# A change to a kernel

A Trainium2 kernel in raw Bass. Each change is traced through the code before it is run; then its result is given, and at the end why.

## The inputs

The reference program's inputs, by name, type and shape:

~~~text
L0_attn_x: float32 [2, 2048, 256]
L0_attn_Wq1: float32 [256, 256]
L0_attn_Wq2: float32 [256, 256]
L0_attn_Wk1: float32 [256, 256]
L0_attn_Wk2: float32 [256, 256]
L0_attn_Wv: float32 [256, 512]
L0_attn_Wo: float32 [512, 256]
L0_attn_lq1: float32 [16, 16]
L0_attn_lk1: float32 [16, 16]
L0_attn_lq2: float32 [16, 16]
L0_attn_lk2: float32 [16, 16]
L0_ffn_w1_w: float32 [1024, 256]
L0_ffn_w1_s: float32 [1024]
L0_ffn_w2_w: float32 [1024, 256]
L0_ffn_w2_s: float32 [1024]
L0_ffn_h1_w: float32 [1024, 1024]
L0_ffn_h1_s: float32 [1024]
L0_ffn_h2_w: float32 [1024, 1024]
L0_ffn_h2_s: float32 [1024]
L0_ffn_w3_w: float32 [256, 1024]
L0_ffn_w3_s: float32 [256]
~~~

## The kernel

This version passes the check below. Parts that the changes do not touch are left out, as marked.

~~~python
import math
from contextlib import ExitStack
import concourse.bass as bass
from concourse import mybir
F32 = mybir.dt.float32
F32R = mybir.dt.float32r
BF16 = mybir.dt.bfloat16
I32 = mybir.dt.int32
ACT = mybir.ActivationFunctionType
ALU = mybir.AluOpType
AXIS = mybir.AxisListType
BATCH, SEQ, EMBED = 2, 2048, 256
HEADS, HEAD_DIM = 16, 16
VALUE_DIM = 2 * HEAD_DIM
HIDDEN = 1024
TOKENS = BATCH * SEQ
PARTS = 128
TILE = 512
SUBS = TILE // PARTS
TILES = TOKENS // TILE
BLOCKS = TOKENS // PARTS
EC = EMBED // PARTS
# ... lines 23 to 34 left out
HALF_ROWS = 64
ONES_ROW = 32
KINDS = ("q1", "q2", "k1", "k2")
CHUNK = HIDDEN
FFN_CHUNKS = {"w1t": (0, 2), "w2t": (2, 4), "h1t": (4, 12), "h2t": (12, 20), "w3t": (20, 22)}
CHUNKS = 22
EARLY_CHUNKS = 7
LAYERS = 2 * HC
SAFE_BOUND = 30.0
BOUND_MARGIN = 1.02
def ffn_views(whole):
    views = {name: whole[:, a:b, :] for name, (a, b) in FFN_CHUNKS.items()}
    views["w3t"] = views["w3t"].rearrange("p a (c e) -> p (a c) e", e=EMBED)
    return views
def layer_kernel(nc, x, xt, wqk, wv, wo, lq1, lk1, lq2, lk2, ffn, scales, s3, out):
    qk_raw = nc.dram_tensor("qk_raw", (2, EMBED, 2, TOKENS), F32, kind="Internal").ap()
    values = nc.dram_tensor("values", (HEADS, PARTS, BLOCKS, VALUE_DIM), F32, kind="Internal").ap()
    shift = nc.dram_tensor("shift", (SHIFT_ROWS, HEADS, 2, TOKENS), F32, kind="Internal").ap()
    ones = nc.dram_tensor("ones", (HALF_ROWS - SCORE_ROWS, TOKENS), F32, kind="Internal").ap()
    diffs = nc.dram_tensor("diffs", (BLOCKS, PARTS, HEADS, VALUE_DIM), F32, kind="Internal").ap()
    with ExitStack() as ctx:
        def sb(name, shape, dt=F32):
            return ctx.enter_context(nc.sbuf_tensor(name, shape, dt))
# ... lines 58 to 64 stand in the diff
        )
        for n, name in enumerate(("s1", "s2", "hs1", "hs2")):
            keep[name] = keep["scales"][:, n, :]
        finish = ctx.enter_context(Room(nc, "finish"))
        sems, finish_credits = finish_sems(finish)
        max_sems, max_credits = maximum_sems(finish)
        attn_sems, attn_credits = attention_sems(finish)
        with ExitStack() as weights:
            whole = weights.enter_context(nc.sbuf_tensor("ffn_r", [PARTS, CHUNKS, CHUNK], F32R))
            rounded = ffn_views(whole)
            early = early_buffers(nc)
            with Room(nc, "heads") as room:
                heads = first_head_buffers(room)
                project_phase(nc, keep, whole, heads, xt, wqk, wv, (lq1, lk1, lq2, lk2), ffn, (scales, s3),
                              qk_raw, values, shift, ones, finish_credits + max_credits + attn_credits)
                more_head_buffers(room, heads)
                maximum_phase(nc, keep, max_sems, heads, qk_raw, shift, ones)
                attention_phase(nc, keep, attn_sems, heads, early, qk_raw, shift, ones, values, ffn, whole, x, wo, diffs)
            finish_phase(nc, keep, sems, "split", True, rounded, early, attn_sems["stored"], x, wo, diffs, out)
        whole_w = sb("ffn_f", [PARTS, CHUNKS, CHUNK])
        load_weights_phase(nc, keep, ffn, whole_w)
        finish_phase(nc, keep, sems, "full", False, ffn_views(whole_w), None, attn_sems["stored"], x, wo, diffs, out)
class Room:
    def __init__(self, nc, phase):
        self.nc, self.phase, self.ctx = nc, phase, ExitStack()
    def __enter__(self):
        return self
    def __exit__(self, *a):
        return self.ctx.__exit__(*a)
    def sb(self, name, shape, dt=F32):
        return self.ctx.enter_context(self.nc.sbuf_tensor(f"{self.phase}_{name}", shape, dt))
    def twins(self, name, shape):
        with self.nc.sbuf_tensor(f"{self.phase}_{name}_raw", shape, F32) as raw:
            pass
        return raw, self.sb(name, shape, F32R)
    def ps(self, name, shape):
        return self.ctx.enter_context(self.nc.psum_tensor(f"{self.phase}_{name}", shape, F32))
    def sem(self, name):
# ... lines 103 to 108 stand in the diff
def project_phase(nc, keep, rounded, heads, xt_in, wqk_in, wv_in, lam_in, ffn, ffn_s, qk_raw, values, shift, ones, later_credits):
    scales, s3 = ffn_s
    M_TILES = len(KINDS) * EC
    BANKS = 4
    COPIES = 6
    STAGES = 2
    PASSES = [(0, 0), (1, 0), (0, 1)]
    LAST = TILES - 1
    q0, k0, v0, spare = heads["q_raw"][0], heads["k_raw"][0], heads["v"][0], heads["spare"]
    with Room(nc, "proj") as room:
        wqk_raw, wqk_low = room.twins("wqk_low", [PARTS, len(KINDS), EC, EMBED])
        wqk = [room.sb("wqk_high", [PARTS, len(KINDS), EC, EMBED], F32R), wqk_low]
        wv_raw, wv_low = room.twins("wv_low", [PARTS, EC * HEADS, VALUE_DIM])
        wv = [room.sb("wv_high", [PARTS, EC * HEADS, VALUE_DIM], F32R), wv_low]
        wv_mean = room.sb("wv_mean", [PARTS, EC * HEADS])
        lam_sb = spare[:, :, :].bitcast(F32).rearrange("p n (m c) -> p (n m) c", m=2)
        lam_sum = room.sb("lam_sum", [PARTS, 2, HEADS])
        lam_exp = room.sb("lam_exp", [PARTS, 2, HEADS])
        row_sums = room.sb("row_sums", [PARTS, 2, 2])
        xt_twins = [room.twins(f"xt{u}_low", [PARTS, EC, TILE]) for u in range(2)]
        xt_raw = [raw for raw, _ in xt_twins]
        xt = [[room.sb(f"xt{u}_high", [PARTS, EC, TILE], F32R), low] for u, (_, low) in enumerate(xt_twins)]
        copies = [room.sb(f"copies{n}", [PARTS, TILE]) for n in range(COPIES)]
        biggest = room.sb("biggest", [PARTS, 2, M_TILES // 2, TILES])
        big_col = room.sb("big_col", [PARTS, 2])
        big_all = room.sb("big_all", [PARTS, 2])
        v_sb = [room.sb(f"v{u}", [PARTS, HEADS, SUBS, VALUE_DIM]) for u in range(2)]
        stage = [room.sb(f"stage{n}", [PARTS, CHUNK]) for n in range(STAGES)]
        ident = keep["ident"]
        qk_ps = [room.ps(f"qk_ps{n}", [PARTS, TILE]) for n in range(BANKS)]
        v_ps = [room.ps(f"v_ps{s}", [PARTS, HEADS, VALUE_DIM]) for s in range(SUBS)]
        wqk_loaded = [room.sem(f"wqk_loaded{n}") for n in range(len(KINDS))]
        wv_loaded = room.sem("wv_loaded")
        lam_loaded = room.sem("lam_loaded")
# ... lines 143 to 148 stand in the diff
        preset_stored = room.sem("preset_stored")
        rows_set = room.sem("rows_set")
        ones_done = room.sem("ones_done")
        row_vec = room.sem("row_vec")
        wqk_high_done = room.sem("wqk_high_done")
        wqk_ready = room.sem("wqk_ready")
        wv_centred = room.sem("wv_centred")
        wv_high_done = room.sem("wv_high_done")
        wv_ready = room.sem("wv_ready")
        lam_ready = room.sem("lam_ready")
        exp_done = room.sem("exp_done")
        lam_done = room.sem("lam_done")
        xt_high = room.sem("xt_high")
        xt_ready = room.sem("xt_ready")
        w_rounded = room.sem("w_rounded")
        compared = room.sem("compared")
        qk_projected = room.sem("qk_projected")
        qk_copied = room.sem("qk_copied")
        qk_measured = room.sem("qk_measured")
        copy_stored = [room.sem(f"copy_stored{n}") for n in range(COPIES)]
        v_projected = room.sem("v_projected")
        v_copied = room.sem("v_copied")
        v0_copied = room.sem("v0_copied")
        v_stored = [room.sem(f"v_stored{u}") for u in range(2)]
# ... lines 173 to 177 left out
        def value_tile(t, m):
            s = m - (M_TILES - SUBS) if t == 0 else m
# ... lines 180 to 188 left out
        def _(sp):
# ... lines 190 to 205 left out
            for t in range(TILES):
                for m in range(M_TILES):
                    n = M_TILES * t + m
                    kind, c = divmod(m, EC)
                    if m == 1 and 1 <= t < LAST:
                        sp.wait_ge(qk_projected, M_TILES * t)
                        sp.wait_ge(v_projected, SUBS * t)
                        load_x(t + 1)
                    sp.wait_ge(qk_copied, n + 1)
# ... lines 215 to 231 left out
            for u in range(2):
                sp.wait_ge(v_stored[u], 16 * (TILES // 2))
            for n in range(M_TILES * TILES, M_TILES * TILES + COPIES):
                sp.wait_ge(copy_stored[n % COPIES], copy_free(n))
        @block.gpsimd
        def _(pool):
            for a, value in enumerate((1.0, 0.0)):
                pool.memset(v_sb[a][:, 0:HEADS // 2, :, :], value).then_inc(preset_set, 1)
            pool.memset(ident[:, :], 0.0).then_inc(ident_done, 1)
            pool.wait_ge(ident_done, 1)
            pool.affine_select(out=ident[:, :], in_=ident[:, :], compare_op=ALU.not_equal, fill=1.0, base=0,
# ... lines 243 to 254 left out
            for t in range(TILES):
# ... lines 256 to 260 left out
        def _(act):
# ... lines 262 to 273 left out
            for t in range(TILES):
                for m in range(M_TILES):
                    n = M_TILES * t + m
# ... lines 277 to 280 left out
                    nc.scalar.copy(copies[n % COPIES][:, :], qk_ps[n % BANKS][:, :]).then_inc(qk_copied, 1)
# ... lines 282 to 295 left out
                    if (t, m) == (0, M_TILES - 1):
# ... lines 297 to 299 left out
        def _(dve):
            def low_x(t):
                dve.wait_ge(xt_high, t + 1)
                nc.vector.tensor_tensor(xt[t % 2][1][:, :, :], xt_raw[t % 2][:, :, :], xt[t % 2][0][:, :, :].bitcast(F32), ALU.subtract).then_inc(xt_ready, 1)
            def low_w(n):
                dve.wait_ge(wqk_high_done, n + 1)
                nc.vector.tensor_tensor(wqk[1][:, n, :, :], wqk_raw[:, n, :, :], wqk[0][:, n, :, :].bitcast(F32), ALU.subtract).then_inc(wqk_ready, 1)
            def compare(k):
                dve.wait_ge(w_rounded, k + 1)
                nc.vector.scalar_tensor_tensor(stage[k % STAGES][:, :], rounded[:, k, :].bitcast(F32), 1.0, stage[k % STAGES][:, :],
                                               ALU.mult, ALU.not_equal, accum_out=keep["counts"][:, k:k + 1]).then_inc(compared, 1)
            def lam_products():
                dve.wait_ge(lam_loaded, 16 * 4)
                for n in range(2):
                    nc.vector.tensor_tensor(lam_sb[:, 2 * n, :], lam_sb[:, 2 * n, :], lam_sb[:, 2 * n + 1, :], ALU.mult).then_inc(lam_ready, 1)
                dve.wait_ge(lam_ready, 2)
                for n in range(2):
                    nc.vector.tensor_reduce(lam_sum[:, n, :], lam_sb[:, 2 * n, :].rearrange("p (h d) -> p h d", h=HEADS), AXIS.X, ALU.add).then_inc(lam_ready, 1)
            def mark_rows():
                dve.wait_ge(ident_done, 2)
                by_half = ident[:, :].rearrange("p (s r) -> p s r", s=2)
                for which, places in enumerate((QUERY_PLACES, KEY_PLACES)):
                    nc.vector.tensor_reduce(row_sums[:, which, :], by_half[:, :, place_rows(0, places.index(1))], AXIS.X, ALU.add).then_inc(row_vec, 1)
# ... lines 323 to 328 stand in the diff
            dve.wait_ge(wv_loaded, 16)
            nc.vector.tensor_reduce(wv_mean[:, :], wv_raw[:, :, :], AXIS.X, ALU.add).then_inc(wv_centred, 1)
            dve.wait_ge(wv_centred, 1)
            nc.vector.scalar_tensor_tensor(wv_raw[:, :, :], wv_mean[:, :].unsqueeze(2).to_broadcast([PARTS, EC * HEADS, VALUE_DIM]),
                                           -1.0 / VALUE_DIM, wv_raw[:, :, :], ALU.mult, ALU.add).then_inc(wv_centred, 1)
            dve.wait_ge(wv_high_done, 1)
            nc.vector.tensor_tensor(wv[1][:, :, :], wv_raw[:, :, :], wv[0][:, :, :].bitcast(F32), ALU.subtract).then_inc(wv_ready, 1)
            for t in range(TILES):
                for m in range(M_TILES):
                    n = M_TILES * t + m
                    which = m // EC // 2
                    dve.wait_ge(qk_copied, n + 1)
                    nc.vector.tensor_reduce(biggest[:, which, m % (M_TILES // 2), bass.ts(t, 1)], copies[n % COPIES][:, :], AXIS.X, ALU.max,
                                            apply_absolute_value=True).then_inc(qk_measured, 1)
                    if m == CHUNK_AT and t < EARLY_CHUNKS:
                        compare(t)
                    if t == 0 and m == 5:
                        lam_products()
                    if t == 0 and m == 6:
                        mark_rows()
                    if t == 1 and m == 0:
                        dve.wait_ge(exp_done, 1)
                        nc.vector.scalar_tensor_tensor(keep["neg_lam"][:, :], lam_exp[:, 1, :], -LAM_INIT, lam_exp[:, 0, :], ALU.add, ALU.subtract)
                        dve.wait_ge(row_vec, 4)
                    if m in CUT_AT and t > 0:
                        name = CUT_AT[m]
                        first = 0 if name == "q" else 2 * EC
                        for kind in range(2):
                            made = M_TILES * (t - 1) + first + kind * EC
                            dve.wait_ge(copy_stored[made % COPIES], copy_free(made + COPIES))
                        i = 2 * (t - 1) + (name == "k")
                        cut_piece(nc, dve, heads[f"{name}_raw"][0][:, bass.ts(t - 1, TILE)], heads[name][0][:, bass.ts(t - 1, TILE)], spare[:, 0, :],
                                  keep["low_rows"][:, (name == "k"):(name == "k") + 1], cut_high, i, cut_done)
                    if m == X_AT + 1 and t < LAST:
                        low_x(t + 1)
            dve.wait_ge(qk_measured, TILES * M_TILES)
            nc.vector.tensor_reduce(big_col[:, 0:2], biggest[:, :, :, :].rearrange("p w m t -> p w (m t)"), AXIS.X, ALU.max).then_inc(big_ready, 1)
            dve.wait_ge(big_reduced, 1)
            bound = keep["bound"]
            nc.vector.tensor_tensor(bound[:, 0:1], big_all[:, 0:1], big_all[:, 1:2], ALU.mult).then_inc(flag_steps, 1)
            dve.wait_ge(flag_steps, 1)
            nc.vector.tensor_scalar(bound[:, 1:2], bound[:, 0:1], HEAD_DIM * BOUND_MARGIN, None, ALU.mult).then_inc(flag_steps, 1)
            dve.wait_ge(flag_steps, 2)
            nc.vector.tensor_scalar(keep["exact"][:, :], bound[:, 1:2], SAFE_BOUND / SCALE, None, ALU.is_gt).then_inc(flag_steps, 1)
            nc.vector.scalar_tensor_tensor(keep["safe_row"][:, :], bound[:, 1:2], SAFE_BOUND / SCALE, keep["shift_row"][:, :], ALU.is_le, ALU.mult).then_inc(flag_steps, 1)
            dve.wait_ge(flag_steps, 4)
# ... lines 375 to 380 stand in the diff
                    n = M_TILES * t + m
                    kind, o = divmod(m, EC)
                    if t == 0 and o == 0:
                        pe.wait_ge(wqk_ready, kind + 1)
                    if n >= BANKS:
                        pe.wait_ge(qk_copied, n - BANKS + 1)
                    for c in range(EC):
                        for i, (a, b) in enumerate(PASSES):
                            last = nc.tensor.matmul(qk_ps[n % BANKS][:, :], wqk[a][:, kind, c, o * PARTS:(o + 1) * PARTS], xt[t % 2][b][:, c, :],
                                                    start=(c == 0 and i == 0), stop=(c == EC - 1 and i == len(PASSES) - 1))
                    last.then_inc(qk_projected, 1)
                    s = value_tile(t, m)
                    if s is not None:
                        if t == 0:
                            pe.wait_ge(wv_ready, 1)
                        else:
                            pe.wait_ge(v_copied, SUBS * (t - 1) + s + 1)
                        for c in range(EC):
                            for i, (a, b) in enumerate(PASSES):
# ... lines 400 to 405 stand in the diff
    nc.vector.scalar_tensor_tensor(stack, high.bitcast(F32), low_rows, raw, ALU.mult, ALU.add).then_inc(made, 1)
    dve.wait_ge(made, i + 1)
QUERY_PLACES = (0, 0, 1)
KEY_PLACES = (0, 1, 0)
PIECE = TILE
PIECES = TOKENS // PIECE
STACK_DMAS = 2 * 4
def place_rows(s, place):
    return slice(s * HALF_ROWS + place, s * HALF_ROWS + SCORE_ROWS, len(QUERY_PLACES))
def load_stacks(dma, q, k, qk_raw, ones, sem, head, query_ones, cols):
    for which, stack in enumerate((q, k)):
        for s in range(2):
            rows = qk_raw[which, bass.ts(head, HEAD_DIM), s, cols]
            dma(stack[s * HALF_ROWS:s * HALF_ROWS + SCORE_ROWS, cols],
                rows.unsqueeze(1).to_broadcast([HEAD_DIM, len(QUERY_PLACES), rows.shape[1]])).then_inc(sem, 16)
            row = s * HALF_ROWS + (query_ones, SCORE_ROWS)[which]
            dma(stack[row:(s + 1) * HALF_ROWS, cols], ones[0:(s + 1) * HALF_ROWS - row, cols]).then_inc(sem, 16)
def first_head_buffers(room):
    heads = dict(
        q_raw=[], q=[], k_raw=[], k=[], v=[],
        spare=room.sb("spare", [PARTS, 2, PIECE], F32R),
    )
    more_head_buffers(room, heads)
    return heads
# ... lines 430 to 441 left out
MAX_BANKS = 4
# ... lines 443 to 449 left out
def maximum_phase(nc, keep, sems, heads, qk_raw, shift, ones):
    CHUNKS = MAX_CHUNKS
    NCH = len(CHUNKS)
    BANKS = MAX_BANKS
    CUTS = MAX_CUTS
# ... lines 455 to 460 left out
    with Room(nc, "max") as room:
# ... lines 462 to 467 left out
        s_ps = [room.ps(f"s_ps{n}", [PARTS, TILE]) for n in range(BANKS)]
# ... lines 469 to 471 left out
        def _(pool):
# ... lines 473 to 482 left out
        def _(sp):
# ... lines 484 to 499 left out
        def _(pe):
            exact = pe.value_load(keep["exact"][0:1, 0:1])
            with pe.If(exact != 0):
                pe.wait_ge(const_done, 4)
                with pe.Fori(0, HEADS) as h:
                    pe.wait_ge(halved, HALVINGS * h + HALVINGS)
                    for b in range(BATCH):
                        n = h * BATCH + b
                        for m, (qb, s, c) in enumerate(CHUNKS):
                            cols = min(TILE, (qb + 1) * PARTS - c * TILE)
                            bank = s_ps[m % BANKS]
# ... lines 511 to 513 left out
                            last = nc.tensor.matmul(bank[:, 0:cols], q_sb[rows, b * SEQ + qb * PARTS:b * SEQ + (qb + 1) * PARTS],
                                                    k_sb[rows, b * SEQ + c * TILE:b * SEQ + c * TILE + cols], start=True, stop=not on_diagonal)
                            if on_diagonal:
                                last = nc.tensor.matmul(bank[:, cols - PARTS:cols], ident_b[:, :], future[:, :], start=False, stop=True)
# ... lines 518 to 520 left out
                        nc.tensor.transpose(t_ps[:, :], row_max[:, :], keep["ident"][:, :]).then_inc(transposed, 1)
        @block.vector
        def _(dve):
            exact = dve.value_load(keep["exact"][0:1, 0:1])
            with dve.If(exact != 0):
                nc.vector.memset(chunk_max[:, :, :, :], LOWEST).then_inc(reduced, 1)
                dve.wait_ge(reduced, 1)
                with dve.Fori(0, HEADS) as h:
                    dve.wait_ge(loaded, 16 * STACK_DMAS * h + 16 * STACK_DMAS)
                    for i in range(2 * PIECES):
                        which, piece = divmod(i, PIECES)
                        stack = (q_sb, k_sb)[which][:, bass.ts(piece, PIECE)]
                        raw = raws[which][:, bass.ts(piece, PIECE)]
                        high = heads["spare"][:, 0, :]
                        nc.vector.tensor_copy(high, raw).then_inc(halved, 1)
                        dve.wait_ge(halved, HALVINGS * h + 2 * i + 1)
                        nc.vector.scalar_tensor_tensor(stack, high.bitcast(F32), keep["low_rows"][:, which:which + 1], raw, ALU.mult, ALU.add).then_inc(halved, 1)
                        dve.wait_ge(halved, HALVINGS * h + 2 * i + 2)
                    for b in range(BATCH):
                        n = h * BATCH + b
                        for m, (qb, s, c) in enumerate(CHUNKS):
                            cols = min(TILE, (qb + 1) * PARTS - c * TILE)
                            dve.wait_ge(scored, 1 + n * NCH + m + 1)
                            nc.vector.tensor_reduce(chunk_max[:, s, qb, c:c + 1], s_ps[m % BANKS][:, 0:cols], AXIS.X, ALU.max).then_inc(bank_free, 1)
                        dve.wait_ge(bank_free, BANKS + n * NCH + NCH)
                        dve.wait_ge(transposed, n + 1)
                        nc.vector.tensor_reduce(row_max[:, :].rearrange("p (s q) -> p s q", s=2), chunk_max[:, :, :, :], AXIS.X, ALU.max).then_inc(row_ready, 1)
                        dve.wait_ge(transposed, n + 2)
                        dve.wait_ge(stored, STORES * n + STORES)
                        nc.vector.tensor_scalar(neg[:, :], t_ps[:, :], -1.0, None, ALU.mult).then_inc(cut, 1)
                        dve.wait_ge(cut, CUTS * n + CUTS + 1)
                        nc.vector.tensor_copy(neg_parts[:, 0, :], neg[:, :]).then_inc(cut, 1)
                        dve.wait_ge(cut, CUTS * n + CUTS + 2)
# ... lines 554 to 560 stand in the diff
            return [room.sb(f"{name}{k}", shape, F32R) for k in range(2)]
        early = dict(normed_t=split("normed_t", [PARTS, VC * PARTS]), heads=room.sb("heads", [PARTS, SUBS, HEADS * VALUE_DIM]),
                     mid=room.sb("mid", [PARTS, SUBS, EMBED]), xt=split("xt", [PARTS, EC, TILE]))
        early["wo_raw"], low = room.twins("wo_low", [PARTS, VC, EMBED])
        early["wo"] = [room.sb("wo_high", [PARTS, VC, EMBED], F32R), low]
        for name in ("head_root", "head_quotient", "head_rstd"):
            early[name] = room.sb(name, [PARTS, SUBS * HEADS])
        early["norm"] = norm_buffers(room, "mid")
    return early
def norm_buffers(room, which):
    return dict(
        stats=room.sb(f"{which}_stats", [PARTS, SUBS, 6]), mean_var=room.sb(f"{which}_mean_var", [PARTS, SUBS, 2]),
        var=room.sb(f"{which}_var", [PARTS, SUBS]), root=room.sb(f"{which}_root", [PARTS, SUBS]),
        quotient=room.sb(f"{which}_quotient", [PARTS, SUBS]), rstd=room.sb(f"{which}_rstd", [PARTS, SUBS]),
    )
def attention_sems(room):
    sems = {name: room.sem(f"attn_{name}") for name in
            ("scored", "exp_done", "mask_begun", "masked", "probs_free", "sums_copied", "turned", "sums_bank_free", "vec", "diff_ready", "stored",
             "shift_ready", "shift_added", "cut_high", "cut_done", "w_loaded", "w_rounded", "compared", "wide_ready", "wide_reduced",
             "head_squared", "head_summed", "x_in", "wo_in", "heads_in", "heads_whole", "early_wo_high", "early_wo_low", "early_var_ready", "early_root_ready",
             "early_vec", "early_normed", "early_turned", "early_high", "early_low", "early_projected", "early_added", "early_mid_vec", "early_mid_var_ready",
             "early_mid_root_ready", "early_mid_ready", "half_set")}
    sems["values_loaded"] = [room.sem(f"attn_values_loaded{u}") for u in range(2)]
    sems["stacks_loaded"] = [[room.sem(f"attn_stacks_loaded{u}{b}") for b in range(BATCH)] for u in range(2)]
    credits = [(sems["probs_free"], PROBS), (sems["sums_bank_free"], 2), (sems["turned"], 1), (sems["stored"], 16 * BATCH)]
    return sems, credits
def attention_phase(nc, keep, sems, heads, early, qk_raw, shift, ones, values, ffn, rounded, x, wo, diffs):
    SINGLE_AT = (1, 1, 1, 11)
    PAIR_AT = (2, 6, 7, 10)
    STEPS = []
    for t in range(QUERY_TILES):
        order = [(j,) for j in range(SUBS * t + 1)]
        order.insert(SINGLE_AT[t], (SUBS * t + 2,))
        order.insert(PAIR_AT[t], (SUBS * t + 1, SUBS * t + 3))
        STEPS += [(t, blocks) for blocks in order]
    END = [max(k for k, (t, _) in enumerate(STEPS) if t == tile) for tile in range(QUERY_TILES)]
    UNITS = []
    for k, (t, blocks) in enumerate(STEPS):
        UNITS += [(k, [0, 1])] if blocks[0] == SUBS * t + SUBS // 2 else [(k, [0]), (k, [1])]
    NU = len(UNITS)
    LAST_UNIT = [max(n for n, (step, _) in enumerate(UNITS) if step == k) for k in range(len(STEPS))]
# ... lines 602 to 606 left out
    SLOTS = 3
    D = VALUE_DIM
# ... lines 609 to 619 left out
    CORNERS = [[place for j, _, _, place in laid(k) if j >= SUBS * STEPS[k][0]] for k in range(len(STEPS))]
    with Room(nc, "attn") as room:
# ... lines 622 to 633 left out
        s_ps = [room.ps(f"s_ps{n}", [PARTS, 2, TILE]) for n in range(SLOTS)]
        sums_ps = [room.ps(f"sums_ps{n}", [PARTS, TILE]) for n in range(2)]
# ... lines 636 to 654 left out
        CUTS = len(CUT_ORDER)
# ... lines 656 to 665 left out
        def _(sp):
# ... lines 667 to 690 left out
        def _(pool):
            pool.memset(half[:, :], 0.5).then_inc(half_set, 1)
            for h in range(HEADS):
                for k in range(NS):
# ... lines 695 to 709 left out
                    if h == LAST and k == MID_AT:
                        pool.wait_ge(early_mid_var_ready, 1)
                        pool.tensor_tensor(early["norm"]["root"][:, :], early["norm"]["var"][:, :], half[:, :].to_broadcast([PARTS, SUBS]), ALU.pow).then_inc(early_mid_root_ready, 1)
        @block.scalar
        def _(act):
            for h in range(HEADS):
                for n, (k, batches) in enumerate(UNITS):
# ... lines 717 to 722 left out
                    side_by_side = s_ps[(NU * h + n) % SLOTS][:, :, 0:len(batches) * width].rearrange("p s (b n) -> p s b n", n=width)
                    nc.scalar.activation(weights, side_by_side, ACT.Exp, scale=SCALE).then_inc(exp_done, 1)
        @block.tensor
        def _(pe):
            def scores(h, u, r, first, n):
# ... lines 728 to 739 left out
                for i, b in enumerate(batches):
                    for j, off, width, place in laid(k):
                        col = i * (TILE - start) + place - start
                        for s in range(2):
                            rows = slice(s * HALF_ROWS, s * HALF_ROWS + STACK_ROWS)
                            last = nc.tensor.matmul(s_ps[(NU * h + n) % SLOTS][:, s, col:col + width],
# ... lines 746 to 748 left out
            def weigh(h, u, k):
                t, blocks = STEPS[k]
                sums = sums_ps[t % 2]
# ... lines 752 to 765 left out
            def turn(h, t):
                pe.wait_ge(sums_copied, NT * h + t + 1)
                for i in range(SUBS):
                    last = nc.tensor.transpose(sums_ps[t % 2][:, i * PARTS:(i + 1) * PARTS], sums_sb[:, i * PARTS:(i + 1) * PARTS], keep["ident"][:, :])
                last.then_inc(turned, 1)
            def turn_heads(s):
# ... lines 772 to 776 left out
                for c in range(VC):
                    last = nc.tensor.transpose(sums_ps[1 - s // 2][:, c * PARTS:(c + 1) * PARTS], early["heads"][:, s, c * PARTS:(c + 1) * PARTS], keep["ident"][:, :])
                last.then_inc(early_turned, 1)
            def project(s):
# ... lines 781 to 783 left out
                for c in range(VC):
                    for i, (a, b) in enumerate(EARLY_PASSES):
                        last = nc.tensor.matmul(sums_ps[1 - s // 2][:, 0:EMBED], early["normed_t"][a][:, c * PARTS:(c + 1) * PARTS], early["wo"][b][:, c, :],
                                                start=(c == 0 and i == 0), stop=(c == VC - 1 and i == len(EARLY_PASSES) - 1))
                last.then_inc(early_projected, 1)
            def turn_mid(c):
# ... lines 790 to 793 left out
                    pe.wait_ge(early_low, SUBS + c)
                for s in range(SUBS):
                    last = nc.tensor.transpose(sums_ps[0][:, s * PARTS:(s + 1) * PARTS], early["mid"][:, s, c * PARTS:(c + 1) * PARTS], keep["ident"][:, :])
                last.then_inc(early_turned, 1)
            def use(h, u, first, k):
                if k < 0:
                    if first:
                        return
                    h, u, k = h - 1, 1 - u, k + NS
                weigh(h, u, k)
                if k - TURN_LAG in END:
                    turn(h, END.index(k - TURN_LAG))
                elif k - TURN_LAG + NS in END and not first:
                    turn(h - 1, END.index(k - TURN_LAG + NS))
                if h == LAST:
                    for what, n in EARLY.get(k, []):
                        {"turn": turn_heads, "project": project, "mid": turn_mid}[what](n)
            def head(h, u, r, first, last):
                for k in range(NS):
                    for n, (step, _) in enumerate(UNITS):
                        if step == k:
                            scores(h, u, r, first, n)
                    use(h, u, first, k - LAG)
                if last:
# ... lines 818 to 823 stand in the diff
            def add_shift(t):
                for s in range(2):
                    rows = slice(s * HALF_ROWS + ONES_ROW, (s + 1) * HALF_ROWS)
                    both = q_sb[0][rows, :].rearrange("p (b n) -> p b n", b=BATCH)[:, :, bass.ts(t, TILE)]
                    nc.vector.tensor_scalar(both, both.bitcast(F32), keep["shift_add"][rows, 0:1], None, ALU.add).then_inc(shift_added, 1)
            def finish_query_rows():
                nc.vector.scalar_tensor_tensor(keep["query_rows"][:, :], keep["safe_row"][:, :], -1.0, keep["shift_add"][:, :], ALU.mult, ALU.add).then_inc(shift_ready, 1)
                dve.wait_ge(shift_ready, 1)
                nc.vector.tensor_tensor(keep["query_rows"][:, :], keep["query_rows"][:, :], keep["low_rows"][:, 0:1], ALU.add).then_inc(shift_ready, 1)
                dve.wait_ge(shift_ready, 2)
            def cut_stacks(h, u, b):
                dmas = STACK_DMAS + (2 if b == 0 else 0)
                dve.wait_ge(stacks_loaded[u][b], 16 * dmas * ((h + 1) // 2))
                for i in range(b * EARLY_CUTS, (b + 1) * EARLY_CUTS):
                    name, piece = CUT_ORDER[i]
                    low_rows = keep["query_rows"][:, 0:1] if name == "q" else keep["low_rows"][:, 1:2]
                    cut_piece(nc, dve, heads[f"{name}_raw"][u][:, bass.ts(piece, PIECE)], heads[name][u][:, bass.ts(piece, PIECE)], spare[:, 0, :], low_rows, cut_high, TAIL + CUTS * (h - 1) + i, cut_done)
            def round_half(n):
                k, cols = half_chunk(n)
                dve.wait_ge(w_loaded, 16 * n + 16)
                nc.vector.tensor_copy(rounded[:, k, cols], stage).then_inc(w_rounded, 1)
                dve.wait_ge(w_rounded, n + 1)
                nc.vector.scalar_tensor_tensor(stage, rounded[:, k, cols].bitcast(F32), 1.0, stage, ALU.mult, ALU.not_equal,
                                               accum_out=keep["counts"][:, EARLY_CHUNKS + n:EARLY_CHUNKS + n + 1]).then_inc(compared, 1)
# ... lines 848 to 853 left out
            def copy_sums(h, t):
# ... lines 855 to 857 left out
                nc.vector.tensor_copy(sums_sb[:, :], sums_ps[t % 2][:, :]).then_inc(sums_copied, 1)
            def take_turned(h, t):
                n = NT * h + t
                dve.wait_ge(turned, n + 2)
                nc.vector.tensor_copy(raw[:, :, :, :].rearrange("p k s d -> p (k s d)"), sums_ps[t % 2][:, :]).then_inc(sums_bank_free, 1)
            def finish_tile(h, t):
# ... lines 864 to 874 left out
                nc.vector.scalar_tensor_tensor(rows[:, :, 0:D - 1], raw[:, :, 1, 0:D - 1], keep["neg_lam"][:, bass.ts(h, 1)], raw[:, :, 0, 0:D - 1], ALU.mult, ALU.add).then_inc(vec, 1)
# ... lines 876 to 902 left out
            def early_rstd():
                root, quotient = early["head_root"], early["head_quotient"]
                dve.wait_ge(early_root_ready, 1)
                nc.vector.reciprocal(quotient[:, :], root[:, :]).then_inc(early_vec, 1)
                dve.wait_ge(early_vec, 1)
                nc.vector.tensor_tensor(quotient[:, :], quotient[:, :], head_var[:, :], ALU.mult).then_inc(early_vec, 1)
                dve.wait_ge(early_vec, 2)
                nc.vector.tensor_tensor(quotient[:, :], quotient[:, :], root[:, :], ALU.add).then_inc(early_vec, 1)
                dve.wait_ge(early_vec, 3)
                nc.vector.reciprocal(early["head_rstd"][:, :], quotient[:, :]).then_inc(early_vec, 1)
# ... lines 913 to 915 left out
            def early_norm(s):
                rows = early["heads"][:, s, :].rearrange("p (h d) -> p h d", d=D)
                rstd = early["head_rstd"][:, s * HEADS:(s + 1) * HEADS].unsqueeze(2).to_broadcast([PARTS, HEADS, D])
                nc.vector.scalar_tensor_tensor(rows, rows, 2.0 * (1.0 - LAM_INIT), rstd, ALU.mult, ALU.mult).then_inc(early_normed, 1)
            def early_split(n, high, low):
                bank = sums_ps[1 - n // 2 if n < SUBS else 0]
                dve.wait_ge(early_turned, n + 1)
                nc.vector.tensor_copy(high, bank[:, :]).then_inc(early_high, 1)
                dve.wait_ge(early_high, n + 1)
                nc.vector.tensor_tensor(low, bank[:, :], high.bitcast(F32), ALU.subtract).then_inc(early_low, 1)
            def early_heads(s):
                early_split(s, early["normed_t"][0][:, :], early["normed_t"][1][:, :])
            def early_add(s):
# ... lines 929 to 931 left out
                nc.vector.tensor_tensor(early["mid"][:, s, :], sums_ps[1 - s // 2][:, 0:EMBED], early["mid"][:, s, :], ALU.add).then_inc(early_added, 1)
            def early_mid_stats():
                bufs = early["norm"]
                dve.wait_ge(early_added, SUBS)
                for s in range(SUBS):
                    nc.vector.bn_stats(bufs["stats"][:, s, :], early["mid"][:, s, :]).then_inc(early_mid_vec, 1)
                dve.wait_ge(early_mid_vec, SUBS)
                for s in range(SUBS):
                    nc.vector.bn_aggr(bufs["mean_var"][:, s, :], bufs["stats"][:, s, :]).then_inc(early_mid_vec, 1)
                dve.wait_ge(early_mid_vec, 2 * SUBS)
                nc.vector.tensor_scalar(bufs["var"][:, :], bufs["mean_var"][:, :, 1], LN_EPS, None, ALU.add).then_inc(early_mid_var_ready, 1)
            def early_mid_norm():
                bufs = early["norm"]
                quotient, root = bufs["quotient"], bufs["root"]
                v0 = 2 * SUBS
                dve.wait_ge(early_mid_root_ready, 1)
                nc.vector.reciprocal(quotient[:, :], root[:, :]).then_inc(early_mid_vec, 1)
                dve.wait_ge(early_mid_vec, v0 + 1)
                nc.vector.tensor_tensor(quotient[:, :], quotient[:, :], bufs["var"][:, :], ALU.mult).then_inc(early_mid_vec, 1)
                dve.wait_ge(early_mid_vec, v0 + 2)
                nc.vector.tensor_tensor(quotient[:, :], quotient[:, :], root[:, :], ALU.add).then_inc(early_mid_vec, 1)
                dve.wait_ge(early_mid_vec, v0 + 3)
                nc.vector.tensor_scalar(quotient[:, :], quotient[:, :], 0.5, None, ALU.mult).then_inc(early_mid_vec, 1)
                dve.wait_ge(early_mid_vec, v0 + 4)
                nc.vector.reciprocal(bufs["rstd"][:, :], quotient[:, :]).then_inc(early_mid_vec, 1)
                dve.wait_ge(early_mid_vec, v0 + 5)
                for s in range(SUBS):
                    nc.vector.tensor_scalar(early["mid"][:, s, :], early["mid"][:, s, :], bufs["mean_var"][:, s, 0:1], bufs["rstd"][:, s:s + 1],
# ... lines 960 to 995 left out
            for i, name in enumerate(("q", "k")):
                cut_piece(nc, dve, heads[f"{name}_raw"][0][:, bass.ts(TILES - 1, TILE)], heads[name][0][:, bass.ts(TILES - 1, TILE)], spare[:, 0, :],
# ... lines 998 to 1014 left out
def load_weights_phase(nc, keep, ffn, whole):
    with Room(nc, "wide") as room:
# ... lines 1017 to 1019 left out
        def _(sp):
            wide = sp.value_load(keep["wide"][0:1, 0:1])
            with sp.If(wide != 0):
                for k in range(CHUNKS):
                    sp.dma_start(whole[:, k, :], ffn[k]).then_inc(loaded, 16)
                sp.wait_ge(loaded, 16 * CHUNKS)
def finish_sems(room):
# ... lines 1027 to 1041 left out
    norm_sems = {which: dict(
        vec=room.sem(f"{which}_vec"), aggr_begun=room.sem(f"{which}_aggr_begun"), var_ready=room.sem(f"{which}_var_ready"),
        root_ready=room.sem(f"{which}_root_ready"), ready=room.sem(f"{which}_ready"),
    ) for which in ("mid", "y")}
# ... lines 1046 to 1064 left out
def finish_phase(nc, keep, sems, phase, split, weights, early, diffs_stored, x, wo, diffs, out):
# ... lines 1066 to 1068 left out
    D = VALUE_DIM
    HALF = SUBS // 2
    CUTS = 2 if split else 1
    part_type = F32R if split else F32
    PASSES = [(0, 0), (1, 0), (0, 1)] if split else [(0, 0)]
    with Room(nc, phase) as room:
        if early:
            room.sb("early", [PARTS, EARLY_COLUMNS])
# ... lines 1077 to 1085 left out
        whole = [room.sb(f"whole{n}", [PARTS, TILE]) for n in range(2 * CUTS - 2)]
# ... lines 1087 to 1100 left out
        LAST = TILES - 1
        def all_tiles(eng, begin, tile, end):
            wide = eng.value_load(keep["wide"][0:1, 0:1])
            with eng.If(wide == 0 if split else wide != 0):
# ... lines 1105 to 1109 left out
                else:
                    with eng.Fori(0, (TILES - 2) // 2) as i:
# ... lines 1112 to 1116 left out
        def _(sp):
# ... lines 1118 to 1141 left out
            def end():
                store(LAST)
                sp.wait_ge(stored, 16 + 16 * TILES)
# ... lines 1145 to 1147 left out
        def _(pool):
# ... lines 1149 to 1159 left out
        def _(pe):
            ident = keep["ident"]
            def turn_heads(n, s):
# ... lines 1163 to 1167 left out
                for c in range(VC):
                    last = nc.tensor.transpose(turn_ps[s % 2][:, c * PARTS:(c + 1) * PARTS], heads_sb[:, s, c * PARTS:(c + 1) * PARTS], ident[:, :])
# ... lines 1170 to 1179 left out
            def turn_mid(n, u):
                pe.wait_ge(norm_sems["mid"]["ready"], SUBS * n + SUBS)
                for c in range(EC):
                    for s in range(SUBS):
                        last = nc.tensor.transpose(turn_ps[c][:, s * PARTS:(s + 1) * PARTS], mid[u][:, s, c * PARTS:(c + 1) * PARTS], ident[:, :])
# ... lines 1185 to 1198 left out
            def tile(t, u, r, prior, more):
                pe.wait_ge(xt_ready, EC * t + 2 * EC)
                for m in range(HC):
# ... lines 1202 to 1206 left out
                    for w, bank in zip(("w1t", "w2t"), pair):
                        for c in range(EC):
                            for k in range(CUTS):
                                last = nc.tensor.matmul(bank[:, :], weights[w][:, c, m * PARTS:(m + 1) * PARTS], xt[k][:, c, :],
# ... lines 1211 to 1244 left out
        def _(act):
# ... lines 1246 to 1248 left out
            def norm_root_of(which, n):
                act.wait_ge(norm_sems[which]["var_ready"], n + 1)
                nc.scalar.activation(norm_bufs[which]["root"][:, :], norm_bufs[which]["var"][:, :], ACT.Sqrt).then_inc(norm_sems[which]["root_ready"], 1)
# ... lines 1252 to 1274 left out
            def tile(t, u, r, prior, more):
                for m in range(HC + 1):
# ... lines 1277 to 1282 left out
                    if m > 0 and split:
                        act.wait_ge(gated, n)
                        nc.scalar.copy(hid_a[0][:, m - 1, :], whole[(m - 1) % 2][:, :]).then_inc(gated_high, 1)
                for layer, (hid, s) in enumerate([(hid_b, "hs1"), (hid_a, "hs2")]):
                    for m in range(HC):
# ... lines 1288 to 1294 left out
                        gelu = whole[m % 2][:, :] if split else hid[0][:, m, :]
                        nc.scalar.activation(gelu, hid_ps[m % 4][:, :], ACT.Gelu, scale=keep[s][:, m:m + 1]).then_inc(gelu_done, 1)
                        if split:
                            act.wait_ge(gelu_done, LAYERS * t + LAYERS + n + 1)
                            nc.scalar.copy(hid[0][:, m, :], whole[m % 2][:, :]).then_inc(hid_high, 1)
# ... lines 1300 to 1313 left out
        def _(dve):
# ... lines 1315 to 1321 left out
            def norm_heads(n):
# ... lines 1323 to 1332 left out
                for s in range(SUBS):
                    heads = heads_sb[:, s, :].rearrange("p (h d) -> p h d", d=D)
                    rstd = head_rstd[:, s * HEADS:(s + 1) * HEADS].unsqueeze(2).to_broadcast([PARTS, HEADS, D])
                    nc.vector.scalar_tensor_tensor(heads, heads, 2.0 * (1.0 - LAM_INIT), rstd, ALU.mult, ALU.mult).then_inc(normed_ready, 1)
# ... lines 1337 to 1339 left out
            def norm_stats(which, n, rows):
                bufs, sems = norm_bufs[which], norm_sems[which]
                v0 = (2 * SUBS + 5) * n
                for s in range(SUBS):
                    nc.vector.bn_stats(bufs["stats"][:, s, :], rows[:, s, :]).then_inc(sems["vec"], 1)
                dve.wait_ge(sems["vec"], v0 + SUBS)
                dve.sem_inc(sems["aggr_begun"], 1)
                for s in range(SUBS):
                    nc.vector.bn_aggr(bufs["mean_var"][:, s, :], bufs["stats"][:, s, :]).then_inc(sems["vec"], 1)
                dve.wait_ge(sems["vec"], v0 + 2 * SUBS)
                nc.vector.tensor_scalar(bufs["var"][:, :], bufs["mean_var"][:, :, 1], LN_EPS, None, ALU.add).then_inc(sems["var_ready"], 1)
            def norm_apply(which, n, rows):
                bufs, sems = norm_bufs[which], norm_sems[which]
                v0 = (2 * SUBS + 5) * n + 2 * SUBS
                quotient, root = bufs["quotient"], bufs["root"]
                dve.wait_ge(sems["root_ready"], n + 1)
                nc.vector.reciprocal(quotient[:, :], root[:, :]).then_inc(sems["vec"], 1)
                dve.wait_ge(sems["vec"], v0 + 1)
                nc.vector.tensor_tensor(quotient[:, :], quotient[:, :], bufs["var"][:, :], ALU.mult).then_inc(sems["vec"], 1)
                dve.wait_ge(sems["vec"], v0 + 2)
                nc.vector.tensor_tensor(quotient[:, :], quotient[:, :], root[:, :], ALU.add).then_inc(sems["vec"], 1)
                dve.wait_ge(sems["vec"], v0 + 3)
                nc.vector.tensor_scalar(quotient[:, :], quotient[:, :], 0.5, None, ALU.mult).then_inc(sems["vec"], 1)
                dve.wait_ge(sems["vec"], v0 + 4)
                nc.vector.reciprocal(bufs["rstd"][:, :], quotient[:, :]).then_inc(sems["vec"], 1)
                dve.wait_ge(sems["vec"], v0 + 5)
                for s in range(SUBS):
                    nc.vector.tensor_scalar(rows[:, s, :], rows[:, s, :], bufs["mean_var"][:, s, 0:1], bufs["rstd"][:, s:s + 1],
# ... lines 1368 to 1396 left out
            def tile(t, u, r, prior, more):
                for m in range(HC + 1):
                    n = HC * t + m
                    if m < HC:
# ... lines 1401 to 1406 left out
                        product = whole[m % 2][:, :] if split else hid_a[0][:, m, :]
                        nc.vector.scalar_tensor_tensor(product, hid_ps[2 * (m % 2) + 1][:, :], keep["s2"][:, m:m + 1], gate[m % 2][:, :],
                                                       ALU.mult, ALU.mult).then_inc(gated, 1)
                    if m > 0 and split:
                        dve.wait_ge(gated_high, n)
                        nc.vector.tensor_tensor(hid_a[1][:, m - 1, :], whole[(m - 1) % 2][:, :], hid_a[0][:, m - 1, :].bitcast(F32),
                                                ALU.subtract).then_inc(gated_low, 1)
                for layer, hid in enumerate((hid_b, hid_a)):
                    for m in range(HC):
                        if split:
                            dve.wait_ge(hid_high, LAYERS * t + HC * layer + m + 1)
                            nc.vector.tensor_tensor(hid[1][:, m, :], whole[m % 2][:, :], hid[0][:, m, :].bitcast(F32), ALU.subtract).then_inc(hid_low, 1)
# ... lines 1419 to 1448 left out
def kernel(**inputs):
# ... lines 1450 to 1458 left out
    laid = {
        "x": x,
        "xt": x.reshape(TILES, TILE, EC, PARTS).transpose(0, 3, 2, 1).reshape(TILES, PARTS, EC * TILE),
# ... lines 1462 to 1471 left out
    for name, a in laid.items():
# ... lines 1473 to 1479 left out
~~~

## The check

Each version is built for the chip and then run in the instruction-level simulator with its race detector on. The run must end, and the outputs must be finite and agree with the reference within bounds. A version can fail by a data race, a semaphore race, a deadlock, NaN or inf, wrong values, a read of memory that it has not written, or a refusal by the build. The simulator fills memory that was never written with NaN and refuses most reads of bytes that still belong to an earlier tile.

## Change 1, to the kernel above

~~~diff
--- before.py
+++ after.py
@@ -58,7 +58,7 @@
         keep = dict(
             scales=sb("scales", [PARTS, 4, HC]), counts=sb("counts", [PARTS, 2 * CHUNKS]), wide_col=sb("wide_col", [PARTS, 2]),
             s3=sb("s3", [PARTS, EMBED]),
-            ident=sb("ident", [PARTS, PARTS]), neg_lam=sb("neg_lam", [PARTS, HEADS]),
+            zeros=sb("zeros", [PARTS, PARTS], BF16), ident=sb("ident", [PARTS, PARTS]), neg_lam=sb("neg_lam", [PARTS, HEADS]),
             bound=sb("bound", [PARTS, 2]), exact=sb("exact", [PARTS, 1], I32), wide=sb("wide", [PARTS, 1], I32),
             low_rows=sb("low_rows", [PARTS, 2]), shift_row=sb("shift_row", [PARTS, 1]), safe_row=sb("safe_row", [PARTS, 1]),
             shift_add=sb("shift_add", [PARTS, 1]), query_rows=sb("query_rows", [PARTS, 1]),
@@ -103,6 +103,9 @@
         return self.ctx.enter_context(self.nc.semaphore(f"{self.phase}_{name}"))
     def block(self):
         return self.ctx.enter_context(self.nc.Block())
+def run_idle(nc, keep, bank, times):
+    for _ in range(times):
+        nc.tensor.matmul(bank[:, 0:PARTS], keep["zeros"][:, :], keep["zeros"][:, :], start=True, stop=True)
 def give_credits(eng, credits):
     for sem, n in credits:
         eng.sem_inc(sem, n)
@@ -143,6 +146,7 @@
         scales_loaded = room.sem("scales_loaded")
         x_loaded = [room.sem(f"x_loaded{u}") for u in range(2)]
         w_loaded = [room.sem(f"w_loaded{n}") for n in range(STAGES)]
+        zeros_set = room.sem("zeros_set")
         ident_done = room.sem("ident_done")
         preset_set = room.sem("preset_set")
         ones_stored = room.sem("ones_stored")
@@ -323,6 +327,7 @@
                 nc.vector.tensor_tensor(keep["shift_row"][:, :], by_half[:, 0, SCORE_ROWS:SCORE_ROWS + 1], by_half[:, 1, SCORE_ROWS:SCORE_ROWS + 1], ALU.add).then_inc(row_vec, 1)
                 dve.wait_ge(row_vec, 2)
                 nc.vector.scalar_tensor_tensor(keep["low_rows"][:, :], row_sums[:, :, 0], -1.0, row_sums[:, :, 1], ALU.mult, ALU.subtract).then_inc(row_vec, 1)
+            nc.vector.memset(keep["zeros"][:, :], 0.0).then_inc(zeros_set, 1)
             low_x(0)
             for n in range(len(KINDS)):
                 low_w(n)
@@ -375,6 +380,8 @@
             nc.vector.scalar_tensor_tensor(keep["shift_add"][:, :], bound[:, 1:2], -1.0, keep["safe_row"][:, :], ALU.mult, ALU.mult).then_inc(flag_steps, 1)
         @block.tensor
         def _(pe):
+            pe.wait_ge(zeros_set, 1)
+            run_idle(nc, keep, qk_ps[BANKS - 1], 60)
             for t in range(TILES):
                 pe.wait_ge(xt_ready, t + 1)
                 for m in range(M_TILES):
@@ -400,6 +407,8 @@
                                 last = nc.tensor.matmul(v_ps[s][:, :, :], xt[t % 2][b][:, c, s * PARTS:(s + 1) * PARTS], wv[a][:, c * HEADS:(c + 1) * HEADS, :],
                                                         start=(c == 0 and i == 0), stop=(c == EC - 1 and i == len(PASSES) - 1))
                         last.then_inc(v_projected, 1)
+            pe.wait_ge(qk_copied, M_TILES * TILES - BANKS + 1)
+            run_idle(nc, keep, qk_ps[0], 32)
 def cut_piece(nc, dve, raw, stack, high, low_rows, made_high, i, made):
     nc.vector.tensor_copy(high, raw).then_inc(made_high, 1)
     dve.wait_ge(made_high, i + 1)
@@ -554,7 +563,7 @@
                         nc.vector.tensor_tensor(neg_parts[:, 1, :], neg[:, :], neg_parts[:, 0, :].bitcast(F32), ALU.subtract).then_inc(cut, 1)
 PROBS = 4
 EARLY_PASSES = [(0, 0), (1, 0), (0, 1)]
-EARLY_COLUMNS = 8448
+EARLY_COLUMNS = 8432
 def early_buffers(nc):
     with Room(nc, "early") as room:
         def split(name, shape):
@@ -818,6 +827,8 @@
                     for k in range(NS - LAG, NS):
                         use(h, u, first, k)
                     turn(h, QUERY_TILES - 1)
+                    run_idle(nc, keep, s_ps[0][:, 0, :], 26)
+            run_idle(nc, keep, sums_ps[1], 12)
             all_heads(head)
         @block.vector
         def _(dve):
~~~

### Trace

1. Hunks in order.
 - `keep` gains `zeros`, [128, 128] BF16, 256 bytes per partition.
 - `run_idle` issues `times` matmuls of zeros into columns 0:128 of a bank.
 - Project gains the semaphore `zeros_set`.
 - DVE gains a memset of `zeros`.
 - PE in project gains a wait and 60 idle matmuls on `qk_ps[3]`, and at its end a wait on `qk_copied` and 32 on `qk_ps[0]`.
 - `EARLY_COLUMNS` goes from 8448 to 8432.
 - PE in attention gains 26 idle matmuls on `s_ps[0][:, 0, :]` in the `last` branch, and 12 on `sums_ps[1]` before `all_heads(head)`.

2. Operand legality. Both operands are BF16 in SBUF with 128 partitions. The output is F32 PSUM, 128 columns or 512 bytes, inside one 2 KiB bank. `s_ps[0]` is [128, 2, 512] F32, two banks, and index 0 of its middle dimension leaves [128, 512], which `bank[:, 0:PARTS]` can slice. `start=True, stop=True` makes each matmul its own group. The DVE memset writes BF16 into SBUF, so PSUM's 4-byte rule does not apply.

3. Who writes `zeros` before PE reads it? The only writer is `nc.vector.memset(keep["zeros"][:, :], 0.0).then_inc(zeros_set, 1)`. PE executes `pe.wait_ge(zeros_set, 1)` before its first idle matmul. The increment hangs on the memset itself, so it marks completion. No later printed line writes `zeros`, and `keep` lives for the whole kernel. Attention reads the same bytes on the same PE queue, after that wait.

4. Can the new wait block? The memset precedes `low_x(0)` and its `dve.wait_ge(xt_high, t + 1)`. It needs nothing from PE, so 0 becomes 1 once and PE proceeds. `zeros_set` has one increment and one wait, so no other increment can satisfy it.

5. The 60 idle matmuls on `qk_ps[3]`. The bank's first real user is n = 3, whose first pass has `start=True` (c = 0, i = 0) and so overwrites. The Trainium skill's PSUM page says matmuls start and complete in program order, so the 60 land first. ACT reads bank 3 only after n = 3 is projected; its exact wait is left out, but it counts `qk_projected`, which the idle matmuls do not increment. All counts stay 8t + m + 1. Bits set in bank 3 by idle matmuls are cleared by n = 3's `start`.

6. The 32 at project's end. M_TILES = 8, TILES = 8, BANKS = 4, so the wait is `qk_copied >= 61`. Bank 0 serves n = 0, 4, ..., 60. Copies run on strict-FIFO ACT with one increment each: `nc.scalar.copy(copies[n % COPIES][:, :], qk_ps[n % BANKS][:, :]).then_inc(qk_copied, 1)`. Count 61 means n = 60 has left the bank. Copies 61, 62 and 63 read banks 1, 2 and 3, which are other banks. DVE measures `copies`, not PSUM. The total reaches 64, so the wait is met. PE already waited for 60 at n = 63; ACT needs only `qk_projected` to reach 61, already issued, plus free copy buffers. No cycle arises.

7. Does a copy of values touch bank 0? Values use `v_ps[s]`, four separate banks, 4 + 4 = 8 in all. [128, 16, 32] F32 is exactly 2 KiB, so there is no sharing.

8. Idle matmuls at attention's start on `sums_ps[1]`. PSUM there is 3 × 2 + 2 = 8 banks, all taken. Earlier readers of the bytes of `sums_ps[1]` are in the project block. Are they finished? PE now reaches this bank without the waits that used to stand ahead of its first write. The separate `nc.Block()` phases have to close first; the code of that closing is not printed. For project, SP waits within the block for every `v_stored` and `copy_stored`, which follow the PSUM copies. In the maximum phase, the last read of `t_ps` feeds `neg` and then stores. The buffers of each room are likewise recycled at that boundary, so the boundary likely joins the engines. Inside attention, the first real writer is weigh with t = 1, later on the same queue; DVE's `copy_sums` follows `weigh` through semaphores. ACT touches `s_ps`, not sums.

9. The 26 at the end on `s_ps[0][:, 0, :]`. Steps per tile are 3, 7, 11 and 15, so NS = 36. Four steps are single units and 32 are double, so NU = 68. For h = 15, NU·h = 1020, which is 0 mod 3. Slot 0 is last used by n = 66 (1086 mod 3 = 0), batch 0 of step 35. ACT's exp reads it. Could that still run? The branch first performs `use` for k up to NS - 1 = 35, and `weigh(h, u, 35)` multiplies the probabilities that exp produced. Its wait lines are left out, but they must cover exp of both n = 66 and n = 67 for the weights to be valid, and ACT is FIFO. After them PE issues `turn`, then the idle matmuls. The slot's reader is therefore complete. DVE's late work (`take_turned`, the early functions) reads `sums_ps`, a different bank.

10. Does the branch repeat? It stands under `if last:` beside the final `turn(h, QUERY_TILES - 1)`, so it belongs to the last head. Repetition for another head would already disturb the `turned` counts.

11. After attention, the finish phase reuses banks. PE writes them first with matmuls or transposes in queue order, and other engines read behind PE increments. The idle writes precede all of these.

12. `EARLY_COLUMNS`. Early buffers in columns: normed_t 2 × 512 = 1024; heads 2048; mid 1024; xt 2 × 1024 = 2048; wo_low 1024 (its raw twin is at the same place); wo_high 1024; three head buffers 3 × 64 = 192; norm 24 + 8 + 4 × 4 = 48. The sum is 8432, precisely the new constant. The old 8448 is 16 columns more. Would rounding each tensor to 32 bytes explain it? The four 16-byte norm tensors would add 64 bytes, 16 columns, exactly. In that case `quotient` and `rstd`, at bytes 192 and 224 past the 8384th column, fall outside the reservation.

13. Do those matter in finish? Both are consumed by `early_mid_norm` in attention's DVE stream, whose output is in `mid`. `mid` and `xt` lie far below column 8384. The finish phase has its own `norm_bufs`. Printed lines show no finish read of the early rstd. Overlap of dead scratch is harmless, and either reading of the rounding leaves live bytes reserved.

14. Space. Growth is 256 bytes everywhere, and 192 net in the split finish phase. The totals cannot be formed, since the head, attention and finish allocations are partly left out. The trimmed constant hints that the finish phase is tight, which leaves some risk of refusal. One semaphore is added; the core has 256, of which some are reserved.

15. Values. Idle outputs are zeros in banks whose next user starts a fresh group; no open accumulation group shares them: bank 3 before any group, bank 0 after its last, `sums_ps[1]` before its first, `s_ps[0]` after its last.

16. Weighing. No certain fault was found. The riskiest new access is the write of `s_ps[0]` after the last head, closed by `use(h, u, first, k)` up to NS - 1 ahead of it; next is bank 0, closed by `pe.wait_ge(qk_copied, M_TILES * TILES - BANKS + 1)`. The remaining doubt is SBUF space. The forecast is a pass.

Verdict before the run: it passes the check (chance of passing: 86 in 100).

### Result

The version failed with a data race.

~~~text
RaceCondition: Single-core race (core 0)
WRITE(early_mid_quotient) without proper synchronization with prior op WRITE(split_square0) which is Pool instruction #293, but this WRITE is only synchronized with Pool instructions through #292.
Prior Instruction I-17431 :  PL TensorTensor wait:S[finish_summed]>=9 out=[dt.float32@split_square0_set:[[512, 128], [1, 512]]] in=[dt.float32@early_heads_set:[[2048, 128], [1, 512]], dt.float32@early_heads_set:[[2048, 128], [1, 512]]] op=AluOpType.mult  update:S[finish_squared]++1
Current Instruction I-22823 : DVE Reciprocal wait:S[finish_mid_root_ready]>=2 out=[dt.float32@early_mid_quotient_set:[[4, 128], [1, 4]]] in=[dt.float32@early_mid_root_set:[[4, 128], [1, 4]]]  update:S[finish_mid_vec]++1
~~~

## Trying a fix

Step 12 found it: with 32-byte rounding, `quotient` starts exactly where 8432 columns end, so `split_square0` was allocated over it. Pool #293 writes that square; DVE's finish-phase Reciprocal, synchronized through #292, writes `early_mid_quotient`. Restoring 8448 reserves the 16 missing columns, covering `rstd` too.

~~~diff
--- before.py
+++ after.py
@@ -564,5 +564,5 @@
 PROBS = 4
 EARLY_PASSES = [(0, 0), (1, 0), (0, 1)]
-EARLY_COLUMNS = 8432
+EARLY_COLUMNS = 8448
 def early_buffers(nc):
     with Room(nc, "early") as room:
~~~

The padded early buffers need 8384 + 64 = 8448 columns, so later finish buffers start past `quotient` and `rstd`, and the overlap disappears. The idle matmuls and `zeros` stay. The split finish phase needs 64 bytes more per partition than the version that built, and its total is not printed, so a refusal for space is possible. A later fault in the finish phase could also have been hidden. Both seem unlikely, since the old reservation was 8448. Chance of passing: 93 in 100.

The patched version was refused by the build.

~~~text
AssertionError: ran out of SBUF while allocating tensor split_y_quotient (dt.float32[128, 4]); need 16B, have 16B (base=229328, top=229344)
  line 83, in layer_kernel: finish_phase(nc, keep, sems, "split", True, rounded, early, attn_sems["stored"], x, wo, diffs, out)
  line 1101, in finish_phase: norm_bufs = {"mid": early["norm"] if early else norm_buffers(room, "mid"), "y": norm_buffers(room, "y")}
  line 583, in norm_buffers: quotient=room.sb(f"{which}_quotient", [PARTS, SUBS]), rstd=room.sb(f"{which}_rstd", [PARTS, SUBS]),
  line 95, in sb: return self.ctx.enter_context(self.nc.sbuf_tensor(f"{self.phase}_{name}", shape, dt))
~~~

### A second try, on top of the first

The first cause is not contradicted, since the run ended in the build, but its patch fell short: 64 more bytes overflow SBUF, a shortage the short reservation hid. `split_y_quotient` needs 16 bytes and the allocator reports 16 left, from base 229328 to top 229344. Starts are rounded to 32 bytes: 229328 rounds up to 229344, the top itself, so nothing fits, and `rstd` is still to come. The 256 bytes of `zeros` used the slack. `norm_buffers` wastes space: `var`, `root`, `quotient` and `rstd` hold 16 bytes each in 32-byte slots, 128 bytes for 64. One tensor for the four makes the early norm buffers 96 + 32 + 64 = 192 bytes, 48 columns, so 8384 + 48 = 8432 columns cover every early buffer. The y buffers shrink too, and `zeros` keeps its shape.

~~~diff
--- before.py
+++ after.py
@@ -564,5 +564,5 @@
 PROBS = 4
 EARLY_PASSES = [(0, 0), (1, 0), (0, 1)]
-EARLY_COLUMNS = 8448
+EARLY_COLUMNS = 8432
 def early_buffers(nc):
     with Room(nc, "early") as room:
@@ -578,8 +578,9 @@
     return early
 def norm_buffers(room, which):
+    packed = room.sb(f"{which}_packed", [PARTS, 4, SUBS])
     return dict(
         stats=room.sb(f"{which}_stats", [PARTS, SUBS, 6]), mean_var=room.sb(f"{which}_mean_var", [PARTS, SUBS, 2]),
-        var=room.sb(f"{which}_var", [PARTS, SUBS]), root=room.sb(f"{which}_root", [PARTS, SUBS]),
-        quotient=room.sb(f"{which}_quotient", [PARTS, SUBS]), rstd=room.sb(f"{which}_rstd", [PARTS, SUBS]),
+        var=packed[:, 0, :], root=packed[:, 1, :],
+        quotient=packed[:, 2, :], rstd=packed[:, 3, :],
     )
 def attention_sems(room):
~~~

The early buffers now end where the reservation ends, so finish buffers cannot cover `quotient` or `rstd`. The split phase gets its old 8432 columns, with which change 1 built, and saves 64 bytes more in the y buffers. Printed users index the four names in two dimensions, which the slices accept, and their bytes stay disjoint. Left-out users likely do the same. The remaining risks are such a user and a later fault that the race hid; both look small. Chance of passing: 91 in 100.

The patched version passed the check.

The run confirms that packing `var`, `root`, `quotient` and `rstd` lets 8432 columns hold the early buffers and that the split phase then fits; it was not run on a chip. The patch cures the fault and gives up no part of the change. The 32-byte rounding of starts is inferred from the addresses in the refusal, and the pass does not show how much space is left. The first forecast called a refusal unlikely "since the old reservation was 8448"; that ignored the 256 bytes of `zeros`.

## Why change 1 failed

The deciding rule is that a reservation has to cover, padding included, every earlier buffer that the later phase still uses. It comes from `room.sb("early", [PARTS, EARLY_COLUMNS])`, together with `norm_bufs = {"mid": early["norm"] if early else norm_buffers(room, "mid"), ...`, which the refusal prints. Before the change, 8448 columns protected these bytes. On a chip, not run here, data could be corrupted: two engines write different data to the same bytes with no order between them, and the Trainium skill calls unsynchronised access to the same memory a real hazard.

The trace in hindsight. Step 13 is wrong: "The finish phase has its own `norm_bufs`" and "Overlap of dead scratch is harmless". Step 12 had already found that `quotient` and `rstd` fall outside the reservation. Their lifetime was then judged from `early_mid_norm` alone, and the construction of `norm_bufs`, left out of the listing and shown later by the refusal, was filled in by assumption.

Printed code pointed the other way. `finish_phase` receives `early` and reserves its full size, the old 8448 covered even the last padded tensor, and `norm_buffers(room, which)` is generic, called for `"mid"`, one of the two names in `norm_sems`.

Step 13's "either reading of the rounding leaves live bytes reserved" is false for the same reason. Step 16 narrows the doubt to SBUF space and so passes over the lifetime of these buffers. Step 14 took the trimmed constant only as a sign of tight space. Space was indeed tight: the first try was refused for it, and the patched version had to save bytes to keep 8432. The recounts of steps 9 and 12 hold: 36 steps, 68 units, 8432 columns of data, 64 bytes of padding.

To carry over. When a change shrinks a hand-written reservation over buffers kept from an earlier phase, add up their padded sizes, not their data sizes. Treat any named buffer beyond the end as live until a line shows that the later phase never uses it.
